# Attention and Mamba state-space layers over a 64 by 64 feature map

A Trainium2 kernel in Tile, and a series of changes to it. Each change is traced through the code, then its result is given.

For each of four images the kernel keeps the feature map `x` in SBUF and runs it through two attention layers and two kinds of Mamba layer. An attention layer normalises strips of eight columns, scans them, projects queries, keys and values, picks windows in `routing`, and then loops in `window_phase` over pairs of windows. TensorE does projections, scores and transposes into PSUM, ScalarE the exponentials and many evictions, VectorE reductions and taps, and GpSimd much of the SBUF elementwise work. The image `vimg` holds the values shifted down nine rows, so that the positional convolution of strip `s` reads rows 8s+8 to 8s+17 and stores its result in rows 8s to 8s+7, where `own_rows` and `project` find it. Tagged tiles with fixed slot counts and tracked data dependences order the engines, inside a section opened with `tc.manual_schedule()`.

## The inputs

The reference program's inputs, by name, type and shape:

~~~text
x: float32 [4, 256, 64, 64]
L0_conv_w1a: float32 [256, 256]
L0_conv_b1a: float32 [256]
L0_conv_w2a: float32 [256, 256]
L0_conv_b2a: float32 [256]
L0_conv_w1b: float32 [256, 256]
L0_conv_b1b: float32 [256]
L0_conv_w2b: float32 [256, 256]
L0_conv_b2b: float32 [256]
L0_conv_qkv_w: float32 [768, 256]
L0_conv_qkv_b: float32 [768]
L0_conv_wo_w: float32 [256, 256]
L0_conv_wo_b: float32 [256]
L0_conv_lepe_w: float32 [256, 1, 3, 3]
L0_conv_lepe_b: float32 [256]
L1_conv_w1a: float32 [256, 256]
L1_conv_b1a: float32 [256]
L1_conv_w2a: float32 [256, 256]
L1_conv_b2a: float32 [256]
L1_conv_w1b: float32 [256, 256]
L1_conv_b1b: float32 [256]
L1_conv_w2b: float32 [256, 256]
L1_conv_b2b: float32 [256]
L1_conv_qkv_w: float32 [768, 256]
L1_conv_qkv_b: float32 [768]
L1_conv_wo_w: float32 [256, 256]
L1_conv_wo_b: float32 [256]
L1_conv_lepe_w: float32 [256, 1, 3, 3]
L1_conv_lepe_b: float32 [256]
L2_conv_pe: float32 [4096, 256]
L2_conv_order: int32 [4096]
L2_conv_norm_w: float32 [256]
L2_conv_norm_b: float32 [256]
L2_conv_in_proj_w: float32 [1024, 256]
L2_conv_conv_w: float32 [512, 4]
L2_conv_conv_b: float32 [512]
L2_conv_x_proj_w: float32 [48, 512]
L2_conv_dt_proj_w: float32 [512, 16]
L2_conv_dt_proj_b: float32 [512]
L2_conv_A_log: float32 [512, 16]
L2_conv_D: float32 [512]
L2_conv_out_proj_w: float32 [256, 512]
L3_conv_ln_g: float32 [256]
L3_conv_ln_b: float32 [256]
L3_conv_ln1_g: float32 [64]
L3_conv_ln1_b: float32 [64]
L3_conv_in_proj_w: float32 [64, 256]
L3_conv_conv_w: float32 [128, 4]
L3_conv_conv_b: float32 [128]
L3_conv_x_proj_w: float32 [128, 36]
L3_conv_dt_proj_w: float32 [4, 128]
L3_conv_dt_proj_b: float32 [128]
L3_conv_A_log: float32 [128, 16]
L3_conv_Dparam: float32 [128]
L3_conv_out_proj_w: float32 [128, 64]
L3_conv_skip_scale: float32 [1]
L3_conv_fc1_w: float32 [64, 256]
L3_conv_fc1_b: float32 [256]
L3_conv_fc2_w: float32 [256, 64]
L3_conv_fc2_b: float32 [64]
L3_conv_outc_w: float32 [256, 256]
L3_conv_bn_g: float32 [256]
L3_conv_bn_b: float32 [256]
L3_conv_bn_m: float32 [256]
L3_conv_bn_v: float32 [256]
~~~

## The kernel

This version passes the check below. Parts that the changes do not touch are left out, as marked.

~~~python
from contextlib import ExitStack
import concourse.bass as bass
import concourse.tile as tile
from concourse import mybir
from concourse.masks import make_identity
from concourse._compat import with_exitstack
F32 = mybir.dt.float32
BF16 = mybir.dt.bfloat16
U32 = mybir.dt.uint32
AF = mybir.ActivationFunctionType
ALU = mybir.AluOpType
AX = mybir.AxisListType
ET = mybir.EngineType
PSUM = bass.MemoryType.PSUM
DRAM = bass.MemoryType.DRAM
P = 128
NB = 4
C = 256
S = 64
T = S * S
NW = 8
NH = 4
TOPK = 4
SCALE = C ** -0.5
DS = 16
NT = 512
NC = 1024
W1A, W2A, W1B, W2B, WQ, WK, WV, WO = (i * C for i in range(8))
B1A, B2A, B1B, B2B, BQ, BK, BV, BO, LEPE_B, LEPE_W = 0, 2, 4, 6, 8, 10, 12, 14, 16, 18
ATT_VEC = LEPE_W + 18
# ... lines 31 to 35 left out
class Net:
    def __init__(self, tc, ctx):
        self.tc = tc
        self.nc = nc = tc.nc
        self.const = const = ctx.enter_context(tc.tile_pool(name="const", bufs=1))
        self.small = ctx.enter_context(tc.tile_pool(name="small", bufs=2))
        self.ident = const.tile([P, P], F32, name="ident")
        make_identity(nc, self.ident)
        self.minus = const.tile([P, P], BF16, name="minus")
        nc.vector.tensor_scalar(self.minus, self.ident, -1.0, None, ALU.mult)
        self.one_ln = const.tile([P, P], F32, name="one_ln")
        nc.vector.memset(self.one_ln, 1.0 / C)
        self.one_gn = const.tile([P, P], F32, name="one_gn")
        nc.vector.memset(self.one_gn, 1.0 / (2 * S * C))
        self.minus_half = const.tile([P, 1], F32, name="minus_half")
        nc.vector.memset(self.minus_half, -0.5)
        self.one_half = const.tile([P, P], F32, name="one_half")
# ... lines 53 to 55 left out
        pick = const.tile([P, DS], F32, name="pick_f")
        nc.vector.tensor_tensor(pick, self.ident[:, 0:DS], self.ident[:, 32 : 32 + DS], ALU.add)
        self.pick = const.tile([P, DS], BF16, name="pick")
        nc.vector.tensor_tensor(self.pick, pick, self.ident[:, 64 : 64 + DS], ALU.add)
        self.eps = const.tile([P, 1], F32, name="eps")
        nc.vector.memset(self.eps, 1e-5)
    def attention_layers(self, x, w_drams, v_drams):
        tc, nc = self.tc, self.nc
        with ExitStack() as ctx:
            wp = ctx.enter_context(tc.tile_pool(name="at_w", bufs=1))
            big = ctx.enter_context(tc.tile_pool(name="at_b", bufs=1))
            norm = ctx.enter_context(tc.tile_pool(name="at_n", bufs=2))
            dram = ctx.enter_context(tc.tile_pool(name="at_d", bufs=1, space=DRAM))
            ctx.enter_context(tc.manual_schedule())
            nc.scalar.preload_act_table_set("exp_and_others")
            y = big.tile([P, 2, S, S], F32, name="att_y")
            ywin = big.tile([P, 2, NW, NW], F32, name="att_ywin")
            vimg = big.tile([P, 2, S + 10, S + 2], F32, name="vimg")
            nc.gpsimd.memset(vimg[:, :, :, 0 : S + 2 : S + 1], 0.0)
            nc.gpsimd.memset(vimg[:, :, S + 9 : S + 10, :], 0.0)
            qbuf = [
                [big.tile([P, 2, NW, 2, 64], F32, name=f"q{i}{m}") for m in range(2)]
# ... lines 78 to 83 left out
            for i in range(2):
                vec = wp.tile([P, ATT_VEC], F32, name=f"att_v{i}")
                nc.sync.dma_start(vec, v_drams[i])
                half_b2b = wp.tile([P, 2], F32, name=f"half_b2b{i}")
                nc.vector.tensor_scalar(half_b2b, vec[:, B2B : B2B + 2], 0.5, None, ALU.mult)
                neg_bq = wp.tile([P, 2], F32, name=f"neg_bq{i}")
                nc.vector.tensor_scalar(neg_bq, vec[:, BQ : BQ + 2], -SCALE, None, ALU.mult)
                layers.append(dict(
                    vec=vec, half_b2b=half_b2b, neg_bq=neg_bq, xn={},
                    w=w_drams[i].rearrange("(k p) n -> p k n", p=P),
                ))
            def load_scan_weights(lay):
                lay["wa"] = wp.tile([P, 2, 4 * C], F32, tag="wa", name="att_wa")
                nc.sync.dma_start(lay["wa"], lay["w"][:, :, 0 : 4 * C])
            def load_attention_weights(lay):
                lay["wb"] = wp.tile([P, 2, 4 * C], F32, tag="wb", name="att_wb")
                nc.sync.dma_start(lay["wb"], lay["w"][:, :, 4 * C :])
            strip = [slice(s * 8, s * 8 + 8) for s in range(NW)]
            def gn(lay, s, psum):
                xs = x.rearrange("p (c h w) -> p c w h", c=2, w=S)[:, :, strip[s], :]
                box = {}
                def wide(t):
                    return t.rearrange("p (o w u) -> p o w u", o=1, u=1).to_broadcast([P, 2, 8, S])
                def columns(tag, part):
                    ps = psum().tile([P, NT], F32, tag="mm", name=f"gn_{tag}")
                    nc.tensor.matmul(
                        ps[:, 0:8], self.one_gn,
                        part.rearrange("p (g o) -> p g o", o=1).to_broadcast([P, 4, 2]),
                        start=True, stop=True,
                    )
                    return ps[:, 0:8]
                def sums():
                    box["s1"] = self.small.tile([P, 4], F32, tag="gn_s1", name="gn_s1")
                    xr = x.rearrange("p (n w) -> p n w", w=S)[:, :, strip[s]]
                    nc.vector.tensor_reduce(
                        box["s1"], xr.rearrange("p n (g t) -> p g n t", t=2), AX.XY, ALU.add
                    )
                def center():
                    pm = columns("pm", box["s1"])
                    mean = self.small.tile([P, 8], F32, tag="gn_mean", name="gn_mean")
                    nc.vector.tensor_copy(mean, pm)
                    lay["xn"][s] = xn = norm.tile([P, 2, 8, S], F32, tag="xn", name="att_xn")
                    nc.gpsimd.tensor_tensor(xn, xs, wide(mean), ALU.subtract)
                def square():
                    sq = norm.tile([P, 2, 8 * S], F32, tag="sq", name="gn_sq", bufs=1)
                    nc.scalar.activation(
                        sq, lay["xn"][s].rearrange("p c w h -> p c (w h)"), AF.Square
                    )
                    box["s2"] = self.small.tile([P, 4], F32, tag="gn_s2", name="gn_s2")
                    nc.vector.tensor_reduce(
                        box["s2"], sq.rearrange("p c (g n) -> p g c n", g=4), AX.XY, ALU.add
                    )
                def scale():
                    pv = columns("pv", box["s2"])
                    rstd = self.small.tile([P, 8], F32, tag="gn_rstd", name="gn_rstd")
                    nc.vector.tensor_scalar(rstd, pv, 1e-5, None, ALU.add)
                    nc.gpsimd.tensor_tensor(
                        rstd, rstd, self.minus_half.to_broadcast([P, 8]), ALU.pow
                    )
                    xn = lay["xn"][s]
                    nc.gpsimd.tensor_tensor(xn, xn, wide(rstd), ALU.mult)
                return sums, center, square, scale
            def conv(psum, w, w0, src, m):
                ps = psum.tile([P, NT], F32, tag="mm", name="conv_ps")
# ... lines 148 to 153 left out
            def lepe(lay, s, psum=None):
                vec = lay["vec"]
                box = {}
                def tap(m, kh, kw):
                    def step():
                        out = acc = vimg[:, m, 8 * s : 8 * s + 8, 1 : S + 1]
                        if psum:
                            if kh == 0 and kw == 0:
                                box[m] = psum.tile([P, NT], F32, tag="lp", name="lp", bufs=1)
                            acc = box[m].rearrange("p (w h) -> p w h", h=S)
                            if kh < 2 or kw < 2:
                                out = acc
                        win = vimg[:, m, 8 * s + 8 + kw : 8 * s + 16 + kw, kh : kh + S]
                        i = LEPE_W + m * 9 + kh * 3 + kw
                        if kh == 0 and kw == 0:
                            nc.vector.tensor_scalar(
                                out, win, vec[:, i : i + 1],
                                vec[:, LEPE_B + m : LEPE_B + m + 1], ALU.mult, ALU.add,
                            )
                        else:
                            nc.vector.scalar_tensor_tensor(
                                out, win, vec[:, i : i + 1], acc, ALU.mult, ALU.add
                            )
                    return step
                return [tap(m, kh, kw) for m in range(2) for kh in range(3) for kw in range(3)]
            kvd = dram.tile([NW * NW, 64, 2 * C], F32, name="kv_dram")
            kvd_w = kvd.rearrange("(a b) p f -> b p a f", b=NW)
            def queries(lay, s, m, psum):
                src = y[:, :, strip[s], :].rearrange("p c w h -> p c (w h)")
                ps = conv(psum, lay["wb"], WQ - 4 * C, src, m)
                q = qbuf[s % 2][m]
                def evict():
                    for h in range(NH):
                        rows = slice(h * 32, h * 32 + 32)
                        b, h2 = divmod(h, 2)
                        nc.scalar.activation(
                            q[rows, b, :, h2, :].rearrange("p w (j i) -> p w j i", i=8),
                            ps[rows].rearrange("p (j w i) -> p w j i", j=8, i=8),
                            AF.Identity, bias=lay["neg_bq"][rows, m : m + 1], scale=-SCALE,
                        )
                def double():
                    for b in range(2):
                        here, there = slice(b * 64, b * 64 + 64), slice(64 - b * 64, 128 - b * 64)
                        nc.sync.dma_start(q[there, b], q[here, b])
                return evict, double
            def scan_phase(lay, work, psum, tail):
                vec = lay["vec"]
                def hidden(name, w0, src, func, bias, scale=1.0):
                    t = work.tile([P, 2, NT], F32, tag=name, name=name, bufs=1)
                    def half(m):
                        ps = conv(psum, lay["wa"], w0, src, m)
                        nc.scalar.activation(t[:, m], ps, func, bias=bias[:, m : m + 1], scale=scale)
                    return t, half
                def scan(s, f, z):
                    nc.vector.tensor_scalar(f, f, 0.5, 0.5, ALU.mult, ALU.add)
                    nc.vector.scalar_tensor_tensor(z, f, 1.0, z, ALU.subtract, ALU.mult)
                    fr = f.rearrange("p c (w h) -> p c w h", h=S)
                    nc.gpsimd.memset(fr[:, 0, :, S - 1 : S], 0.0)
                    nc.gpsimd.memset(fr[:, 1, :, 0:1], 0.0)
                    ys = y[:, :, strip[s], :].rearrange("p c w h -> p c (w h)")
                    nc.vector.tensor_tensor_scan(
# ... lines 215 to 225 left out
                def keys_values(s):
                    src = y[:, :, strip[s], :].rearrange("p c w h -> p c (w h)")
                    vst = work.tile([P, 2, NW, 64], F32, tag="vst", name="vst", bufs=1)
                    for m in range(2):
                        ps = conv(psum, lay["wb"], WV - 4 * C, src, m)
                        img = vimg[:, m, 9 + s * 8 : 17 + s * 8, 1 : S + 1]
                        nc.scalar.activation(
                            img, ps.rearrange("p (w h) -> p w h", h=S), AF.Identity,
                            bias=vec[:, BV + m : BV + m + 1],
                        )
                        nc.gpsimd.tensor_copy(
                            vst[:, m].rearrange("p w (j i) -> p w j i", i=8),
                            img.rearrange("p j (w i) -> p w j i", i=8),
                        )
                    kst = work.tile([P, NW, 2, 64], F32, tag="kst", name="kst", bufs=1)
                    for m in range(2):
                        ps = conv(psum, lay["wb"], WK - 4 * C, src, m)
                        nc.scalar.activation(
                            kst[:, :, m, :].rearrange("p w (j i) -> p w j i", i=8),
                            ps.rearrange("p (j w i) -> p w j i", j=8, i=8), AF.Identity,
                            bias=vec[:, BK + m : BK + m + 1],
                        )
                    for b in range(2):
# ... lines 249 to 252 left out
                    vt = [
                        psum.tile([P, 2, C], F32, tag="vt", name="vt_ps", bufs=2) for i in range(2)
# ... lines 255 to 262 left out
                    vn = work.tile([P, NW // 2, C], F32, tag="vn", name="vn", bufs=1)
# ... lines 264 to 307 left out
            def routing(lay, work, psum):
                qk = []
                for w0, b0 in ((WQ, BQ), (WK, BK)):
                    m_t = work.tile([P, 2, 64], F32, tag="qkwin", name="qkwin", bufs=2)
                    for m in range(2):
                        ps = psum.tile([P, NT], F32, tag="mm", name="win_ps")
                        for k in range(2):
                            c0 = w0 - 4 * C + m * P
                            nc.tensor.matmul(
                                ps[:, 0:64], lay["wb"][:, k, c0 : c0 + P],
                                ywin[:, k].rearrange("p a b -> p (a b)"),
                                start=(k == 0), stop=(k == 1),
                            )
                        nc.scalar.activation(
                            m_t[:, m, :], ps[:, 0:64], AF.Identity,
                            bias=lay["vec"][:, b0 + m : b0 + m + 1], scale=1.0 / 64,
                        )
                    qk.append(m_t)
                ps = psum.tile([P, NT], F32, tag="mm", name="logit_ps")
                for m in range(2):
                    nc.tensor.matmul(
                        ps[0:64, 0:64], qk[0][:, m, :], qk[1][:, m, :],
                        start=(m == 0), stop=(m == 1),
                    )
                logit = self.small.tile([64, 64], F32, tag="logit", name="logit")
                nc.vector.tensor_copy(logit, ps[0:64, 0:64])
                top = self.small.tile([64, 8], F32, tag="top", name="top")
                nc.vector.max(top, logit)
                idx = self.small.tile([64, 8], U32, tag="idx", name="idx")
                nc.vector.max_index(idx, top, logit)
                return idx
            def window_phase(lay, work, psum, idx, nxt):
# ... lines 340 to 342 left out
                def window(i, w):
                    sj, a = divmod(i, 4)
                    return (2 * a + w) * NW + sj
# ... lines 346 to 356 left out
                def gather(i):
                    if i < n_pair:
                        for w, win in enumerate(regs.pop(i)):
                            kv[i, w] = t = work.tile([P, 2, 2 * C], F32, tag="kv", name="kv", bufs=6)
# ... lines 361 to 367 left out
                def scores(i):
                    sj, a = divmod(i, 4)
                    for w in range(2 if i < n_pair else 0):
                        sc[w] = psum.tile([P, 2, 4, P], F32, tag="sc", name="sc", bufs=2)
# ... lines 372 to 383 left out
                def smallest(i, w):
                    if i < n_pair:
                        mn[w] = self.small.tile([P, 4], F32, tag="mn", name="mn", bufs=4)
                        nc.vector.tensor_reduce(
                            mn[w], sc[w].rearrange("p r c n -> p c r n"), AX.XY, ALU.min
                        )
                def exps(i, w, part=range(4)):
                    if i < n_pair:
                        if 0 in part:
                            sm[i, w] = self.small.tile([P, 4], F32, tag="sm", name="sm", bufs=4)
                            pr[i, w] = work.tile([P, 4, 2, 2, 64], F32, tag="pr", name="pr", bufs=2)
                        t = pr[i, w]
                        for cq in part:
                            nc.scalar.activation(
                                t[:, cq].rearrange("p j r t -> p r j t"),
                                sc[w][:, :, cq, :].rearrange("p r (j t) -> p r j t", j=2),
                                AF.Exp, bias=mn[w][:, cq : cq + 1], scale=-1.0,
                                accum_out=sm[i, w][:, cq : cq + 1],
                            )
                def normalise(i, w):
                    if i < n_pair:
                        t, s = pr[i, w], sm.pop((i, w))
                        nc.vector.reciprocal(s, s)
                        t = t.rearrange("p c j r t -> p c (j r t)")
                        nc.gpsimd.tensor_tensor(
                            t, t, s.rearrange("p (a o) -> p a o", o=1).to_broadcast([P, 4, 256]),
                            ALU.mult,
                        )
                pt, pts = {}, {}
                def turn(i, w):
                    pt[w] = [
                        psum.tile([P, 4, P], F32, tag="pt", name="pt_ps", bufs=2) for j in range(2)
                    ]
                    t = pr.pop((i, w))
                    for j in range(2):
                        for cq in range(4):
                            nc.tensor.transpose(
                                pt[w][j][:, cq, :], t[:, cq, j].rearrange("p r t -> p (r t)"),
                                self.ident,
                            )
                    pts[w] = [
                        work.tile([P, 4, P], F32, tag=f"pts{j}", name="pts", bufs=2)
                        for j in range(2)
                    ]
                def turned(w, j):
                    if j == 0:
                        nc.vector.tensor_copy(pts[w][0], pt[w][0])
                    else:
                        nc.scalar.activation(pts[w][1], pt[w][1], AF.Copy)
                def values(i, w):
                    if w == 0:
                        ov[i] = psum.tile([P, 2, 2, 8, 2, 8], F32, tag="ov", name="ov_ps", bufs=1)
                    t = kv.pop((i, w))
                    for m in range(2):
                        for j in range(2):
                            for b in range(2):
                                cq = 2 * m + b
                                c0 = C + cq * 64
                                nc.tensor.matmul(
                                    ov[i][b * 64 : b * 64 + 64, m, :, :, w, :],
                                    t[:, j, c0 : c0 + 64], pts[w][j][:, cq, :],
                                    start=(j == 0), stop=(j == 1),
                                )
                def own_rows(i):
                    if i >= 0:
                        sj, a = divmod(i, 4)
                        for r in range(4):
                            rows = slice(r * 32, r * 32 + 32)
                            out = vimg[rows, :, 8 * sj : 8 * sj + 8, 1 + a * 16 : 17 + a * 16]
                            nc.vector.tensor_tensor(
                                out, ov[i][rows, :, r % 2].rearrange("p m j w i -> p m j (w i)"),
# ... lines 455 to 457 left out
                def project(s, m, psum):
                    src = vimg[:, :, 8 * s : 8 * s + 8, 1 : S + 1]
                    ps = conv(psum, wb, WO - 4 * C, src, m)
                    def add():
                        xs = x.rearrange("p (c h w) -> p c w h", c=2, w=S)[:, m, strip[s], :]
                        nc.vector.scalar_tensor_tensor(
                            xs, ps.rearrange("p (w h) -> p w h", h=S),
                            vec[:, BO + m : BO + m + 1], xs, ALU.add, ALU.add,
                        )
                    return add
# ... lines 468 to 473 left out
                for w in range(2):
                    smallest(0, w)
                    exps(0, w)
                    normalise(0, w)
                taps = lepe(lay, NW - 2) + lepe(lay, NW - 1)
                if nxt:
                    load_scan_weights(nxt)
                    head = [g for s in range(2) for g in gn(nxt, s, lambda: psum)]
                double = None
                for i in range(n_pair):
                    sj, a = divmod(i, 4)
                    add = evict = None
                    gather(i + 2)
                    if double:
                        double()
                        double = None
                    indices(i + 3)
                    scores(i + 1)
                    smallest(i + 1, 0)
                    turn(i, 0)
                    smallest(i + 1, 1)
                    exps(i + 1, 0, (0, 1))
                    turned(0, 0)
                    turned(0, 1)
                    exps(i + 1, 0, (2, 3))
                    own_rows(i - 1)
                    if a == 3 and sj + 2 < NW:
                        evict, double = queries(lay, sj + 2, 0, psum)
                    elif a == 0 and 1 < sj + 1 < NW:
                        evict, double = queries(lay, sj + 1, 1, psum)
                    elif a in (1, 2) and sj:
                        add = project(sj - 1, a - 1, psum)
                    normalise(i + 1, 0)
                    turn(i, 1)
                    exps(i + 1, 1)
                    turned(1, 0)
                    turned(1, 1)
                    if add:
# ... lines 512 to 517 left out
                    for t in taps[4 * i // 3 : 4 * (i + 1) // 3]:
                        t()
                    if nxt and i >= n_pair - 8:
                        head[i - n_pair + 8]()
                def tail(m):
                    def step():
                        if m == 0:
                            own_rows(n_pair - 1)
                        project(NW - 1, m, box["psum"])()
                    return step
                box = {}
                return box, [tail(0), tail(1)]
            load_scan_weights(layers[0])
            with tc.tile_pool(name="at_p0", bufs=2, space=PSUM, reuse_waits="tile") as psum:
                box = {"psum": psum}
                g = [gn(layers[0], s, lambda: box["psum"]) for s in range(2)]
                for step in (g[0][0], g[1][0], g[0][1], g[0][2], g[0][3], g[1][1], g[1][2]):
                    step()
            tail = g[1][3:]
            for i, lay in enumerate(layers):
                with tc.tile_pool(name=f"at_a{i}", bufs=1, reuse_waits="tile") as work, tc.tile_pool(
                    name=f"at_p{i}", bufs=5, space=PSUM, reuse_waits="tile"
                ) as psum:
# ... lines 541 to 543 left out
                    for t in lepe(lay, NW - 3, psum):
                        t()
                with tc.tile_pool(name=f"at_c{i}", bufs=1, reuse_waits="tile") as work, tc.tile_pool(
                    name=f"at_q{i}", bufs=1, space=PSUM, reuse_waits="tile"
                ) as psum:
                    nxt = layers[i + 1] if i + 1 < len(layers) else None
                    box, tail = window_phase(lay, work, psum, idx, nxt)
                    if nxt is None:
                        box["psum"] = psum
                        for t in tail:
                            t()
    def col_stats(self, x, work, psum, tag="sq", bufs=2):
        nc = self.nc
        n_mm = 2 * T // NT
        pm = psum.tile([P, NT], F32, tag="mm", name="cs_pm")
# ... lines 559 to 562 left out
        mean = self.small.tile([P, 32], F32, tag="cs_m", name="cs_m")
        nc.vector.tensor_reduce(
            mean, pm.rearrange("p (n g t) -> p g n t", g=32, t=2), AX.XY, ALU.add
        )
        nc.vector.tensor_scalar(mean, mean, 1.0 / (2 * S), None, ALU.mult)
        neg = self.small.tile([P, 1], F32, tag="cs_a", name="cs_a")
        nc.vector.tensor_reduce(neg, mean, AX.X, ALU.add)
        nc.vector.tensor_scalar(neg, neg, -1.0 / 32, None, ALU.mult)
        pv = psum.tile([P, NT], F32, tag="mm", name="cs_pv")
        for k in range(0, n_mm, 2):
            sq = work.tile([P, 2, NT], F32, tag=tag, name="cs_sq", bufs=bufs)
            nc.scalar.activation(
                sq.rearrange("p a t -> p (a t)"), x[:, k * NT : (k + 2) * NT], AF.Square, bias=neg
            )
            for i in range(2):
                nc.tensor.matmul(
                    pv, self.one_ln, sq[:, i, :], start=(k + i == 0), stop=(k + i == n_mm - 1)
                )
        var = self.small.tile([P, 32], F32, tag="cs_v", name="cs_v")
# ... lines 582 to 584 left out
        dm = self.small.tile([P, 32], F32, tag="cs_d", name="cs_d")
        nc.vector.tensor_scalar(dm, mean, neg, None, ALU.add)
        nc.vector.tensor_tensor(dm, dm, dm, ALU.mult)
        nc.vector.scalar_tensor_tensor(var, var, 1.0 / (2 * S), dm, ALU.mult, ALU.subtract)
        return mean, var
    def scan_blocks(self, blocks, loop, psum, psb, psy):
# ... lines 591 to 594 left out
        def load_c(i):
            if i < len(slots):
                blk, n = slots[i]
                cb[i] = loop.tile([P, NC], F32, tag="cb", name="cb", bufs=4)
                nc.sync.dma_start(cb[i], blk["cd"][n].partition_broadcast(P))
        def spread(i):
            if i < len(slots):
                blk, n = slots[i]
                pb[i] = psb.tile([P, NC], F32, tag="pb", name="pb")
                for ss in halves:
                    nc.tensor.matmul(
                        pb[i][:, ss], self.pick[:, n : n + 1].to_broadcast([P, P]),
                        blk["parts"][:, ss], start=True, stop=True,
                    )
        def decay(i):
            if i < len(slots):
                blk, n = slots[i]
                da[i] = loop.tile([P, NC], F32, tag="da", name="da", bufs=4)
# ... lines 613 to 617 left out
        def finish(blk, step):
# ... lines 619 to 621 left out
            if step in (1, 2):
                ss = halves[step - 1]
                blk["out"] = ps = psum.tile([P, NT], F32, tag="mm", name="fin_ps")
# ... lines 625 to 631 left out
        def gate(blk, half):
            ss = halves[half]
            nc.vector.tensor_tensor(blk["zs"][:, ss], blk["out"], blk["zs"][:, ss], ALU.mult)
# ... lines 635 to 640 left out
        for i, (blk, n) in enumerate(slots):
            nc.vector.tensor_tensor(pb[i], blk["du"], pb[i], ALU.mult)
            h[i] = loop.tile([P, NC], F32, tag="h", name="h", bufs=3)
# ... lines 644 to 646 left out
            hc = loop.tile([P, NC], F32, tag="hc", name="hc", bufs=2)
# ... lines 648 to 656 left out
            if n == 0:
                blk["y"] = psy.tile([P, NC], F32, tag="y", name="y")
# ... lines 659 to 673 left out
    def exp_ln_tables(self):
        self.nc.scalar.preload_act_table_set("natural_log_exp_and_others")
    def rsqrt(self, out, v, bias):
        self.nc.scalar.activation(out, v, AF.Ln, bias=bias)
        self.nc.scalar.activation(out, out, AF.Exp, scale=-0.5)
    def eps_row(self, wp, var):
        row = wp.tile([P, 32, 2], F32, name="eps_row")
# ... lines 681 to 685 left out
    def norm_steps(self, src, dst, erow, gain, shift, work, psum, keep=True):
        nc = self.nc
        box = {}
        def mean():
            box["pm"] = pm = psum.tile([P, NT], F32, tag="mm", name="ln_pm")
            for c in range(2):
                nc.tensor.matmul(pm, self.one_ln, src()[:, c, :], start=(c == 0), stop=(c == 1))
        def center():
# ... lines 694 to 698 left out
            box["sq"] = sq = (
                work.tile([P, 2, NT], F32, tag="sq", name="ln_sq") if keep else src()
            )
            nc.scalar.activation(sq, dst, AF.Square)
        def deviation():
            pv = psum.tile([P, NT], F32, tag="mm", name="ln_pv")
# ... lines 705 to 707 left out
            box["rs"] = rs = work.tile([P, NT], F32, tag="rs", name="ln_rs")
# ... lines 709 to 726 left out
    def scan_consts(self, wp, al, d):
        nc = self.nc
        nb = d.shape[1]
        a_neg = wp.tile([P, nb, DS], F32, name="a_neg")
        nc.scalar.activation(a_neg, al.rearrange("p (b n) -> p b n", n=DS), AF.Exp)
        nc.vector.tensor_scalar(a_neg, a_neg, -1.0, None, ALU.mult)
        diag_d = wp.tile([P, nb, P], F32, name="diag_d")
# ... lines 734 to 736 left out
    def delta_steps(self, blk, wdt, dtb, work, psum):
        nc = self.nc
        def proj(s):
            if s == 0:
                for key in ("delta", "du"):
                    blk[key] = work.tile([P, NC], F32, tag=key, name=key)
            ps = psum.tile([P, NT], F32, tag="mm", name="dt_ps")
# ... lines 744 to 750 left out
        def add():
            nc.vector.scalar_tensor_tensor(
                blk["delta"], blk["du"], 0.0, blk["delta"], ALU.max, ALU.add
            )
        def times_u():
            nc.gpsimd.tensor_tensor(blk["du"], blk["delta"], blk["u"], ALU.mult)
        return lambda: proj(0), lambda: proj(NT), add, times_u
    def table(self, bct, parts, s, psum, project):
        nc = self.nc
        ss = slice(s * NT, s * NT + NT)
        ps = psum.tile([P, NT], F32, tag="mm", name="x_ps")
# ... lines 762 to 769 left out
    def fold_taps(self, wxi, win, cw, loop, n):
        nc = self.nc
        cwb = loop.tile([P, NC], F32, tag="cb", name="cwb", bufs=4)
# ... lines 773 to 778 left out
    def mamba_layer(self, x, pe_dram, w_in, w_cw, w_x, w_dt, w_out, v_dram):
        tc, nc = self.tc, self.nc
        ND = 4
        with ExitStack() as ctx:
            wp = ctx.enter_context(tc.tile_pool(name="m2_w", bufs=1))
            work = ctx.enter_context(tc.tile_pool(name="m2_a", bufs=2))
            loop = ctx.enter_context(tc.tile_pool(name="m2_b", bufs=2))
            dram = ctx.enter_context(tc.tile_pool(name="m2_d", bufs=2, space=DRAM))
            psum = ctx.enter_context(tc.tile_pool(name="m2_p", bufs=2, space=PSUM))
            psb = ctx.enter_context(tc.tile_pool(name="m2_q", bufs=2, space=PSUM))
            psy = ctx.enter_context(tc.tile_pool(name="m2_y", bufs=1, space=PSUM))
            ctx.enter_context(tc.manual_schedule())
            self.exp_ln_tables()
            vec = wp.tile([P, M2_VEC], F32, name="m2_v")
            nc.sync.dma_start(vec, v_dram)
            wz = wp.tile([P, 2, ND * P], F32, name="m2_wz")
            nc.sync.dma_start(wz, w_in.rearrange("(k p) n -> p k n", p=P)[:, :, ND * P :])
            wx = wp.tile([P, ND, P], F32, name="m2_wx")
            nc.sync.dma_start(wx, w_x.rearrange("(k p) n -> p k n", p=P))
            wdt = wp.tile([P, ND * P], F32, name="m2_wdt")
            nc.sync.dma_start(wdt, w_dt)
            wout = wp.tile([P, ND, C], F32, name="m2_wout")
            nc.sync.dma_start(wout, w_out.rearrange("(k p) n -> p k n", p=P))
            win = loop.tile([P, 2, NT], F32, tag="cb", name="m2_win", bufs=4)
            nc.sync.dma_start(win, w_in.rearrange("(k p) n -> p k n", p=P)[:, :, 0 : ND * P])
            wxi = wp.tile([P, 2, 4, ND * P], F32, name="m2_wxi")
# ... lines 805 to 809 left out
            state = wp.tile([P, ND, DS], F32, name="m2_state")
            mean, var = self.col_stats(x, work, psum, "xn", 2)
            erow = self.eps_row(wp, var)
            dev = wp.tile([P, 32, 2], F32, name="m2_dev")
# ... lines 814 to 829 left out
            def begin(k):
                chunks[k]["xn"] = xn = work.tile([P, 2, NC + 3], F32, tag="xn", name="m2_xn")
                self.halo(xn, chunks[k - 1]["xn"] if k else None)
            def norm(k, s, tag="pe", bufs=1):
                box = {}
                t0 = k * NC + s * NT
                def load():
                    box["pe"] = pe = work.tile([P, 2, NT], F32, tag=tag, name="m2_pe", bufs=bufs)
                    nc.sync.dma_start(pe, pe_c[:, :, t0 : t0 + NT])
# ... lines 839 to 842 left out
                def add():
                    xs = x.rearrange("p (c t) -> p c t", c=2)[:, :, t0 : t0 + NT]
                    nc.gpsimd.tensor_tensor(box["pe"], box["pe"], xs, ALU.add)
# ... lines 846 to 850 left out
            def in_u(k, d, s, i):
                def step():
                    chunk = chunks[k]
                    if s == 0 and i == 0:
                        chunk["u"][d] = work.tile([P, NC], F32, tag="u", name="m2_u", bufs=5)
                        chunk["blocks"][d]["u"] = chunk["u"][d]
                    if i == 0:
                        chunk["ps"] = psum.tile([P, NT], F32, tag="mm", name="u_ps")
                    c = i // 2
                    for j in range(i % 2 * 2, i % 2 * 2 + 2):
                        nc.tensor.matmul(
                            chunk["ps"], wxi[:, c, j, d * P : (d + 1) * P],
                            chunk["xn"][:, c, s * NT + j : s * NT + j + NT],
                            start=(c == 0 and j == 0), stop=(c == 1 and j == 3),
                        )
                    if i == 3:
                        nc.scalar.activation(
                            chunk["u"][d][:, s * NT : s * NT + NT], chunk["ps"], AF.Identity,
                            bias=vec[:, M2_CB + d : M2_CB + d + 1],
                        )
# ... lines 871 to 875 left out
            def in_z(k, d, s):
                def step():
                    blk = chunks[k]["blocks"][d]
                    if s == 0:
                        blk["zs"] = work.tile([P, NC], F32, tag="zs", name="m2_zs", bufs=5)
                    ps = psum.tile([P, NT], F32, tag="mm", name="z_ps")
                    for c in range(2):
                        nc.tensor.matmul(
                            ps, wz[:, c, d * P : (d + 1) * P],
                            chunks[k]["xn"][:, c, 3 + s * NT : 3 + s * NT + NT],
                            start=(c == 0), stop=(c == 1),
                        )
                    nc.scalar.activation(blk["zs"][:, s * NT : s * NT + NT], ps, AF.Copy)
                return step
            def silu(*what):
                def step():
                    for k, d, key in what:
                        t = chunks[k]["blocks"][d][key]
                        nc.scalar.activation(t, t, AF.Silu)
                    self.exp_ln_tables()
                return step
            def x_proj(k, s):
                def project(ps, ss):
                    for d in range(ND):
                        nc.tensor.matmul(
                            ps, wx[:, d, :], chunks[k]["u"][d][:, ss], start=(d == 0),
                            stop=(d == ND - 1),
                        )
                def step():
                    first = chunks[k]["blocks"][0]
                    if s == 0:
                        bct = work.tile([P, NC], F32, tag="bct", name="m2_bct", bufs=1)
                        parts = work.tile([P, NC], BF16, tag="parts", name="m2_parts")
                        cd = dram.tile([DS, NC], F32, tag="cd", name="m2_cd")
                        for blk in chunks[k]["blocks"]:
                            blk["bct"], blk["parts"], blk["cd"] = bct, parts, cd
                    self.table(first["bct"], first["parts"], s, psum, project)
                    if s == 1:
                        nc.sync.dma_start(first["cd"], first["bct"][DS : 2 * DS, :])
# ... lines 915 to 920 left out
            def out_proj(k, s, m):
                box = {}
                def proj(i):
                    if i == 0:
                        box["ps"] = psum.tile([P, NT], F32, tag="mm", name="out_ps")
# ... lines 926 to 931 left out
                def add():
                    t0 = m * T + k * NC + s * NT
                    nc.vector.tensor_tensor(
                        x[:, t0 : t0 + NT], box["ps"], x[:, t0 : t0 + NT], ALU.add
                    )
# ... lines 937 to 947 left out
            for k in range(n_chunk):
                more = k + 1 < n_chunk
                bg = [blk["bg"] for blk in chunks[k]["blocks"]]
                def put(d, where, steps):
                    for i, f in zip(where, steps):
                        bg[d].setdefault(i, []).append(f)
# ... lines 954 to 987 left out
    def later(self, make, n):
        box = []
        def step(i):
            def run():
                if not box:
                    box.extend(make())
                box[i]()
            return run
        return [step(i) for i in range(n)]
    def grouped_mamba_layer(self, x, ws_dram, outc_dram, v_dram, out_b):
        tc, nc = self.tc, self.nc
        w_in, w_cw, w_x, w_dt, w_out, w_f1, w_f2 = ws_dram
        with ExitStack() as ctx:
            wp = ctx.enter_context(tc.tile_pool(name="m3_w", bufs=1))
            work = ctx.enter_context(tc.tile_pool(name="m3_a", bufs=2))
            loop = ctx.enter_context(tc.tile_pool(name="m3_b", bufs=2))
            dram = ctx.enter_context(tc.tile_pool(name="m3_d", bufs=2, space=DRAM))
            psum = ctx.enter_context(tc.tile_pool(name="m3_p", bufs=2, space=PSUM))
            psb = ctx.enter_context(tc.tile_pool(name="m3_q", bufs=2, space=PSUM))
            psy = ctx.enter_context(tc.tile_pool(name="m3_y", bufs=1, space=PSUM))
            ctx.enter_context(tc.manual_schedule())
            self.exp_ln_tables()
            vec = wp.tile([P, M3_VEC], F32, name="m3_v")
            nc.sync.dma_start(vec, v_dram)
            wz = wp.tile([P, 2, P], F32, name="m3_wz")
            win = loop.tile([P, 2, P], F32, tag="cb", name="m3_win", bufs=4)
            wf1 = wp.tile([P, 2, 2 * P], F32, name="m3_wf1")
            wout = wp.tile([P, 2, P], F32, name="m3_wout")
            wf2 = wp.tile([P, 2, 2, P], F32, name="m3_wf2")
# ... lines 1017 to 1025 left out
            wx = wp.tile([P, P], F32, name="m3_wx")
            nc.sync.dma_start(wx, w_x)
            wdt = wp.tile([P, P], F32, name="m3_wdt")
            nc.sync.dma_start(wdt, w_dt)
            woc = wp.tile([P, 2, C], F32, name="m3_woc")
            nc.sync.dma_start(woc, outc_dram.rearrange("(k p) n -> p k n", p=P))
            wxi = wp.tile([P, 2, 4, P], F32, name="m3_wxi")
# ... lines 1033 to 1037 left out
            skip = wp.tile([P, P], F32, name="m3_skip")
            nc.vector.tensor_scalar(skip, self.ident, vec[:, M3_SK : M3_SK + 1], None, ALU.mult)
            for g in range(2):
                r = slice(g * 64, g * 64 + 64)
                wm = self.small.tile([P, 1], F32, tag="wm", name="wm")
# ... lines 1043 to 1045 left out
            f1b = wp.tile([P, 2], F32, name="m3_f1b")
            pf = psum.tile([P, NT], F32, tag="mm", name="pf")
# ... lines 1048 to 1057 left out
            bns = wp.tile([P, 2], F32, name="m3_bns")
            self.rsqrt(bns, vec[:, M3_BV : M3_BV + 2], self.eps)
            nc.vector.tensor_tensor(bns, bns, vec[:, M3_BG : M3_BG + 2], ALU.mult)
            bnb = wp.tile([P, 2], F32, name="m3_bnb")
            nc.vector.tensor_tensor(bnb, bns, vec[:, M3_BM : M3_BM + 2], ALU.mult)
            nc.vector.tensor_tensor(bnb, vec[:, M3_BB : M3_BB + 2], bnb, ALU.subtract)
            state = wp.tile([P, 4, DS], F32, name="m3_state")
# ... lines 1065 to 1075 left out
            def begin(k):
                chunks[k]["xn"] = xn = work.tile([P, 2, NC + 3], F32, tag="xn", name="m3_xn")
                self.halo(xn, chunks[k - 1]["xn"] if k else None)
            def norm(k, s):
                t0 = k * NC + s * NT
                xs = x.rearrange("p (c t) -> p c t", c=2)[:, :, t0 : t0 + NT]
# ... lines 1082 to 1086 left out
            def prep(k, q, also):
# ... lines 1088 to 1091 left out
                def in_u(s, i):
                    if s == 0 and i == 0:
                        blk["u"] = work.tile([P, NC], F32, tag="u", name="m3_u")
                    if i == 0:
                        box["ps"] = psum.tile([P, NT], F32, tag="mm", name="u_ps")
# ... lines 1097 to 1111 left out
                def x_proj(s):
                    if s == 0:
                        blk["bct"] = work.tile([P, NC], F32, tag="bct", name="m3_bct", bufs=1)
                        blk["parts"] = work.tile([P, NC], BF16, tag="parts", name="m3_parts")
                        blk["cd"] = dram.tile([DS, NC], F32, tag="cd", name="m3_cd")
# ... lines 1117 to 1128 left out
            def in_z(k, q):
                def step():
                    c, g = divmod(q, 2)
                    blk = chunks[k]["blocks"][q]
                    blk["zs"] = work.tile([P, NC], F32, tag="zs", name="m3_zs", bufs=5)
                    for s in range(0, NC, NT):
                        ps = psum.tile([P, NT], F32, tag="mm", name="z_ps")
                        nc.tensor.matmul(
                            ps, wz[:, g, :], chunks[k]["xn"][:, c, 3 + s : 3 + s + NT],
                            start=True, stop=True,
                        )
                        nc.scalar.activation(blk["zs"][:, s : s + NT], ps, AF.Copy)
                return step
            def silu_z(k, q):
                zs = chunks[k]["blocks"][q]["zs"]
                nc.scalar.activation(zs, zs, AF.Silu)
            def mlp(k, c, s):
                ss = slice(s * NT, s * NT + NT)
                box = {}
                def out_proj():
                    ps = psum.tile([P, NT], F32, tag="mm", name="m_ps")
# ... lines 1150 to 1154 left out
                    box["sq"] = sq = work.tile([P, 2, NT], F32, tag="sq", name="m_sq")
                    nc.scalar.activation(sq[:, 0, :], ps, AF.Square)
                    nc.scalar.activation(sq[:, 1, :], ps, AF.Copy)
                def deviation():
                    pv = psum.tile([P, NT], F32, tag="mm", name="m_pv")
                    nc.tensor.matmul(pv, self.one_half, box["sq"][:, 0, :], start=True, stop=True)
                    box["rs"] = rs = work.tile([P, NT], F32, tag="rs", name="m_rs")
# ... lines 1162 to 1165 left out
                def fc1():
                    box["hid"] = hid = work.tile([P, 4, NT], F32, tag="hid", name="hid", bufs=1)
                    for i in range(4):
                        g, f = divmod(i, 2)
                        ps = psum.tile([P, NT], F32, tag="mm", name="f1_ps")
# ... lines 1171 to 1175 left out
                def fc2(first):
                    if first:
                        if s == 0:
                            chunks[k]["xo", c] = work.tile([P, NC], F32, tag="xo", name="m3_xo")
                        box["ps"] = psum.tile([P, NT], F32, tag="mm", name="f2_ps")
# ... lines 1181 to 1196 left out
            def out_conv(k, s):
                chunks[k]["yo", s] = []
                for m in range(2):
                    ps = psum.tile([P, NT], F32, tag="mm", name="oc_ps")
# ... lines 1201 to 1205 left out
                    yo = work.tile([P, NT], F32, tag="yo", name="m3_yo", bufs=4)
# ... lines 1207 to 1214 left out
            def out(k, s, m):
                def step():
                    yo = chunks[k]["yo", s][m]
                    t0 = k * NC + s
                    xs = x[:, m * T + t0 : m * T + t0 + NT]
                    nc.gpsimd.tensor_tensor(yo, xs, yo, ALU.add)
                    nc.sync.dma_start(out_b[m * P : (m + 1) * P, t0 : t0 + NT], yo)
# ... lines 1222 to 1229 left out
            for k in range(n_chunk):
                more = k + 1 < n_chunk
                blocks = chunks[k]["blocks"]
                def put(q, where, steps):
                    for i, f in zip(where, steps):
                        blocks[q]["bg"].setdefault(i, []).append(f)
# ... lines 1236 to 1278 left out
def net_kernel(ctx, tc, a, out):
    net = Net(tc, ctx)
    nc = tc.nc
    xp = ctx.enter_context(tc.tile_pool(name="x", bufs=1))
    x_dram = a["x"]
    for b in range(NB):
        x = xp.tile([P, 2 * T], F32, name="x")
# ... lines 1286 to 1298 left out
    def cols(v):
        v = v.reshape(-1, P, *v.shape[1:])
        return np.moveaxis(v, 0, 1).reshape(P, -1)
    def twice(v):
        return np.concatenate([v, v]).reshape(P, 1)
# ... lines 1304 to 1320 left out
    def dt_rows(w):
        zero = np.zeros((P, w.shape[1]), np.float32)
        return np.concatenate([zero[:48], w, zero[: P - 48 - len(w)]])
# ... lines 1324 to 1341 left out
def kernel(**inputs):
# ... lines 1343 to 1348 left out
    for name, v in _layout(inputs).items():
        arrays[f"in_{name}_dram"] = v
        args[name] = nc.dram_tensor(
            f"in_{name}_dram", v.shape, _mybir.dt.from_np(v.dtype), kind="ExternalInput"
        ).ap()
    out = nc.dram_tensor("out_0_dram", (NB, C, T), F32, kind="ExternalOutput").ap()
# ... lines 1355 to 1359 left out
~~~

## The check

Each version is built for the chip and then run in the instruction-level simulator with its race detector on. The run must end, and the outputs must be finite and agree with the reference within bounds. A version can fail by a data race (a PSUM bank conflict among them), a semaphore race, a deadlock, NaN or inf, wrong values, a read of memory that it has not written, or a refusal by the build. The simulator fills memory that was never written with NaN and refuses most reads of bytes that still belong to an earlier tile. Tile gives a tile its slot at its first write; tiles of one tag take their slots in the order in which the code first writes them, while other ready work may be reordered; a deadlock over slots is found when the kernel is built.

## Change 1, to the kernel above

~~~diff
--- before.py
+++ after.py
@@ -151,14 +151,24 @@
                         start=(k == 0), stop=(k == 1),
                     )
                 return ps
-            def lepe(lay, s, psum=None):
-                vec = lay["vec"]
-                box = {}
+            def lepe(lay, s, psum=None, pool=False):
+                vec, box, steps = lay["vec"], {}, []
                 def tap(m, kh, kw):
+                    lep = vimg[:, m, 8 * s : 8 * s + 8, 1 : S + 1]
+                    win = vimg[:, m, 8 * s + 8 + kw : 8 * s + 16 + kw, kh : kh + S]
+                    i = LEPE_W + m * 9 + kh * 3 + kw
+                    w, first = vec[:, i : i + 1], kh == 0 and kw == 0
+                    eng = nc.gpsimd if pool else nc.vector
+                    def product():
+                        both = norm.tile([P, 2, 8, S], F32, tag="sq", name="tap", bufs=1)
+                        box[m] = both[:, m]
+                        eng.tensor_scalar(box[m], win, w, None, ALU.mult)
+                    def add():
+                        eng.tensor_tensor(lep, lep, box[m], ALU.add)
                     def step():
-                        out = acc = vimg[:, m, 8 * s : 8 * s + 8, 1 : S + 1]
+                        out = acc = lep
                         if psum:
-                            if kh == 0 and kw == 0:
+                            if first:
                                 box[m] = psum.tile([P, NT], F32, tag="lp", name="lp", bufs=1)
                             acc = box[m].rearrange("p (w h) -> p w h", h=S)
                             if kh < 2 or kw < 2:
@@ -541,7 +551,7 @@
                     box["psum"] = psum
                     scan_phase(lay, work, psum, tail)
                     idx = routing(lay, work, psum)
-                    for t in lepe(lay, NW - 3, psum):
+                    for t in lepe(lay, NW - 3, psum)[:9]:
                         t()
                 with tc.tile_pool(name=f"at_c{i}", bufs=1, reuse_waits="tile") as work, tc.tile_pool(
                     name=f"at_q{i}", bufs=1, space=PSUM, reuse_waits="tile"
~~~

This change gives `lepe` a `pool` flag and the helpers `product` and `add`, which nothing calls, and runs only the first nine of the steps that `lepe(lay, NW - 3, psum)` returns. Two things are to be checked: whether both channel halves of strip `NW - 3` in `vimg` receive all their taps before `own_rows` adds to them, and whether `step` still binds its own `win` and `i` before using them.

The comprehension that `lepe` returns has `m` outermost, so entries 0 to 8 are `m = 0` and entries 9 to 17 are `m = 1`. With `s = NW - 3 = 5` the taps read rows 48 to 57 of `vimg` and store rows 40 to 47. Entries 0 to 7 gather in the PSUM tile `lp`, and entry 8 stores the sum. The slice `[:9]` ends there, so the bias, the products and the final store of `vimg[:, 1, 40:48, 1:65]` are not issued.

Those rows keep what `keys_values` wrote through `img`: row 40 from strip 3 and rows 41 to 47 from strip 4. The taps in `window_phase` write rows 48 to 63 and do not touch them. `own_rows` adds attention to raw values, and `project` for strip 5 takes both halves of `vimg` and adds into `x` at w = 40 to 47.

For the second place, `step` still assigns `win` and `i` itself before its calls, and `lep` and `first` are bound in `tap`. That holds. The data stay finite, but half of strip 5 lacks its convolution.

Verdict: it gives wrong values.

Result: the version gave wrong values.

~~~text
output 0 (4, 256, 64, 64): relative error 7.315e-02 (under 2e-2 is asked for); farthest at (0, 238, 52, 44): -0.4854375720024109 for 0.7291491627693176
~~~

## Change 2, to the kernel above

~~~diff
--- before.py
+++ after.py
@@ -151,31 +151,38 @@
                         start=(k == 0), stop=(k == 1),
                     )
                 return ps
-            def lepe(lay, s, psum=None):
-                vec = lay["vec"]
-                box = {}
+            def lepe(lay, s, psum=None, pool=False):
+                vec, box, steps = lay["vec"], {}, []
                 def tap(m, kh, kw):
+                    lep = vimg[:, m, 8 * s : 8 * s + 8, 1 : S + 1]
+                    win = vimg[:, m, 8 * s + 8 + kw : 8 * s + 16 + kw, kh : kh + S]
+                    i = LEPE_W + m * 9 + kh * 3 + kw
+                    w, first = vec[:, i : i + 1], kh == 0 and kw == 0
+                    eng = nc.gpsimd if pool else nc.vector
+                    def apart():
+                        both = norm.tile([P, 2, 8, S], F32, tag="sq", name="tap", bufs=1)
+                        box[m] = both[:, m]
+                        eng.tensor_scalar(box[m], win, w, None, ALU.mult)
+                        eng.tensor_tensor(lep, lep, box[m], ALU.add)
                     def step():
-                        out = acc = vimg[:, m, 8 * s : 8 * s + 8, 1 : S + 1]
+                        out = acc = lep
                         if psum:
-                            if kh == 0 and kw == 0:
+                            if first:
                                 box[m] = psum.tile([P, NT], F32, tag="lp", name="lp", bufs=1)
                             acc = box[m].rearrange("p (w h) -> p w h", h=S)
                             if kh < 2 or kw < 2:
                                 out = acc
-                        win = vimg[:, m, 8 * s + 8 + kw : 8 * s + 16 + kw, kh : kh + S]
-                        i = LEPE_W + m * 9 + kh * 3 + kw
-                        if kh == 0 and kw == 0:
-                            nc.vector.tensor_scalar(
-                                out, win, vec[:, i : i + 1],
-                                vec[:, LEPE_B + m : LEPE_B + m + 1], ALU.mult, ALU.add,
-                            )
+                        if first:
+                            bias = vec[:, LEPE_B + m : LEPE_B + m + 1]
+                            eng.tensor_scalar(out, win, w, bias, ALU.mult, ALU.add)
                         else:
-                            nc.vector.scalar_tensor_tensor(
-                                out, win, vec[:, i : i + 1], acc, ALU.mult, ALU.add
-                            )
-                    return step
-                return [tap(m, kh, kw) for m in range(2) for kh in range(3) for kw in range(3)]
+                            eng.scalar_tensor_tensor(out, win, w, acc, ALU.mult, ALU.add)
+                    return apart if pool and not first else step
+                for m in range(2):
+                    for kh in range(3):
+                        for kw in range(3):
+                            steps.append(tap(m, kh, kw))
+                return steps
             kvd = dram.tile([NW * NW, 64, 2 * C], F32, name="kv_dram")
             kvd_w = kvd.rearrange("(a b) p f -> b p a f", b=NW)
             def queries(lay, s, m, psum):
@@ -475,7 +482,9 @@
                     smallest(0, w)
                     exps(0, w)
                     normalise(0, w)
-                taps = lepe(lay, NW - 2) + lepe(lay, NW - 1)
+                for t in lepe(lay, NW - 3)[9:]:
+                    t()
+                taps = [t for s in (NW - 2, NW - 1) for t in lepe(lay, s, pool=True)]
                 if nxt:
                     load_scan_weights(nxt)
                     head = [g for s in range(2) for g in gn(nxt, s, lambda: psum)]
@@ -505,9 +514,10 @@
                         add = project(sj - 1, a - 1, psum)
                     normalise(i + 1, 0)
                     turn(i, 1)
-                    exps(i + 1, 1)
+                    exps(i + 1, 1, (0, 1))
                     turned(1, 0)
                     turned(1, 1)
+                    exps(i + 1, 1, (2, 3))
                     if add:
                         add()
                     normalise(i + 1, 1)
@@ -541,7 +551,7 @@
                     box["psum"] = psum
                     scan_phase(lay, work, psum, tail)
                     idx = routing(lay, work, psum)
-                    for t in lepe(lay, NW - 3, psum):
+                    for t in lepe(lay, NW - 3, psum)[:9]:
                         t()
                 with tc.tile_pool(name=f"at_c{i}", bufs=1, reuse_waits="tile") as work, tc.tile_pool(
                     name=f"at_q{i}", bufs=1, space=PSUM, reuse_waits="tile"
~~~

This change moves the second nine taps of strip `NW - 3` into `window_phase`, puts the last two strips' taps on GpSimd as a product and an addition, and splits `exps(i + 1, 1)`. Two things are to be checked: whether strip `NW - 3` gets each tap once before strip `NW - 2` overwrites rows it reads, and whether `tap` and `gn_sq` can share the one `sq` slot.

With `s = 5` the taps read rows 48 to 57 of `vimg` and store rows 40 to 47. The list has `m` outermost, so `[:9]` after `routing` covers `m = 0` through `lp`, and `[9:]` in `window_phase` covers `m = 1` in place on VectorE: entry 9 stores product plus bias, eight more accumulate. Each tap is issued once. Strip 6 overwrites rows 48 to 55 inside the loop, which follows both, and `own_rows` reaches strip 5 at iteration 21.

`apart` requests the `sq` tile, writes the product and reads it in the addition within one call; `square` likewise writes and reduces `gn_sq` within one call. Both tiles take 4096 bytes per partition. No call ends with the slot's last reader unissued, so each new owner waits on earlier work alone. Product and addition use the same partitions, which the Trainium skill's "GPSIMD Engine Reference" assigns to the same core.

The split `exps(i + 1, 1)` requests `sm` and `pr` in its first part and fills all four columns before `normalise(i + 1, 1)`.

Verdict: it passes the check.

Result: the version passed the check.

## Change 3, on top of change 2

~~~diff
--- before.py
+++ after.py
@@ -159,10 +159,11 @@
                     i = LEPE_W + m * 9 + kh * 3 + kw
                     w, first = vec[:, i : i + 1], kh == 0 and kw == 0
                     eng = nc.gpsimd if pool else nc.vector
-                    def apart():
+                    def product():
                         both = norm.tile([P, 2, 8, S], F32, tag="sq", name="tap", bufs=1)
                         box[m] = both[:, m]
                         eng.tensor_scalar(box[m], win, w, None, ALU.mult)
+                    def add():
                         eng.tensor_tensor(lep, lep, box[m], ALU.add)
                     def step():
                         out = acc = lep
@@ -177,11 +178,11 @@
                             eng.tensor_scalar(out, win, w, bias, ALU.mult, ALU.add)
                         else:
                             eng.scalar_tensor_tensor(out, win, w, acc, ALU.mult, ALU.add)
-                    return apart if pool and not first else step
+                    return [product, add] if pool and not first else [step]
                 for m in range(2):
                     for kh in range(3):
                         for kw in range(3):
-                            steps.append(tap(m, kh, kw))
+                            steps += tap(m, kh, kw)
                 return steps
             kvd = dram.tile([NW * NW, 64, 2 * C], F32, name="kv_dram")
             kvd_w = kvd.rearrange("(a b) p f -> b p a f", b=NW)
@@ -525,7 +526,7 @@
                         evict()
                     values(i, 0)
                     values(i, 1)
-                    for t in taps[4 * i // 3 : 4 * (i + 1) // 3]:
+                    for t in taps[5 * i // 2 : 5 * (i + 1) // 2]:
                         t()
                     if nxt and i >= n_pair - 8:
                         head[i - n_pair + 8]()
~~~

This change splits `apart` into separate list entries `product` and `add`, and issues the longer `taps` list at five entries per two iterations. Two things are to be checked: whether no `square` from `head` claims the single `sq` slot between a `product` and its `add` in a way that closes a wait cycle, and whether all entries run before `own_rows` reaches their strip.

Each strip and `m` now gives one `step` and eight pairs of `product` and `add`: 17 entries, 68 in all. The last group begins at 51, so from 52 on even entries are `product`. With 64 windows, two to a pair, `n_pair` is 32. Iteration 26 runs entries 65 and 66, ending on a `product` that holds the only `sq` slot, and then calls `head[2]`, the first `square`.

The activation of `square` waits for that slot, which entry 67, the `add`, frees. GpSimd meets it in iteration 27, behind `normalise(28, 0)` and `normalise(28, 1)`. Those need the exponentials of pair 28, which ScalarE holds behind `square`. `tc.manual_schedule()` by its name leaves the order to the code, and the Trainium skill's "PSUM — Partial Sum Buffer" calls these engine queues strict FIFO, so the circle closes. `turned(0, 1)` is stuck behind that activation and `turned(0, 0)` behind the `tensor_reduce` of `square` on VectorE, so the two `pt` slots and then the six `kv` slots stay held.

By count the second place holds: strip 6's 34 entries end in iteration 13 and strip 7's in 27, before `own_rows` at 25 and 29. The build stops at the first.

Verdict: it deadlocks.

Result: the version deadlocked.

~~~text
DeadlockException: Deadlock detected!
Tile x_24315 (needed by I-24316, InstDMACopy from kernel.py::1298) is waiting for a slot of tag 'x' (without tag= or offset=, a tile's tag is its name) of pool 'x' (bufs=1); all of that tag's slots are held by x_87.
Tile gn_sq_4617 (needed by I-4618, InstActivation from kernel.py::129) is waiting for a slot of tag 'sq' of pool 'at_n' (bufs=1); all of that tag's slots are held by tap_4615.
Tile pt_ps_4697 (needed by I-4699, InstMatmult from kernel.py::428) is waiting for a slot of tag 'pt' of pool 'at_q0' (bufs=2); all of that tag's slots are held by pt_ps_4669, pt_ps_4670.
[cut]
~~~

## Change 4, to the kernel above

~~~diff
--- before.py
+++ after.py
@@ -515,7 +515,7 @@
                         evict()
                     values(i, 0)
                     values(i, 1)
-                    for t in taps[4 * i // 3 : 4 * (i + 1) // 3]:
+                    for t in taps[2 * i : 2 * i + 2]:
                         t()
                     if nxt and i >= n_pair - 8:
                         head[i - n_pair + 8]()
~~~

This change issues the entries of `taps` two per iteration of the `window_phase` loop in place of four per three iterations. Two things are to be checked: whether the slices run every tap exactly once and in order before `own_rows` reaches strips `NW - 2` and `NW - 1`, and whether the `vimg` rows overwritten at the earlier iterations have no reader still to come.

`taps` holds 18 entries for strip 6 and then 18 for strip 7. The slices `taps[2 * i : 2 * i + 2]` meet without gap or overlap, so entries 0 to 17 run in iterations 0 to 8, entries 18 to 35 in iterations 9 to 17, and later slices are empty. With 64 windows in pairs the loop has 32 iterations, enough for all of them. `own_rows(i - 1)` first touches strip 6 for pair 24 in iteration 25, and strip 7 for pair 28 in iteration 29, so every tap has been issued by then.

Strip 6 overwrites rows 48 to 55 of `vimg` from iteration 0 on. Strip 5's taps read rows 48 to 57, and their loop after `routing` is issued before `window_phase` is called. Strip 7 overwrites rows 56 to 63 from iteration 9 on, and strip 6, which reads rows 56 to 65, has its last tap in iteration 8. Up to iteration 17, `own_rows` and `project` work on strips 0 to 4, which end at row 39. The taps accumulate in place with `psum=None`, so no slot is requested, and all of them stay on VectorE in list order.

Verdict: it passes the check.

Result: the version passed the check.

## Change 5, on top of change 2

~~~diff
--- before.py
+++ after.py
@@ -514,10 +514,9 @@
                         add = project(sj - 1, a - 1, psum)
                     normalise(i + 1, 0)
                     turn(i, 1)
-                    exps(i + 1, 1, (0, 1))
+                    exps(i + 1, 1)
                     turned(1, 0)
                     turned(1, 1)
-                    exps(i + 1, 1, (2, 3))
                     if add:
                         add()
                     normalise(i + 1, 1)
~~~

This change issues all four parts of `exps(i + 1, 1)` before `turned(1, 0)` and `turned(1, 1)`, where two parts previously followed them. Two things are to be checked: whether every column of `pr` and `sm` is written before `normalise(i + 1, 1)` reads it, and whether the slots of `pr`, `pt` and `pts` are released without a wait cycle in this order.

`exps(i + 1, 1)` uses the default `part=range(4)`. As 0 is in it, `sm` and `pr` are requested once, and the loop writes `t[:, cq]` and column `cq` of `sm` for all four `cq`. `normalise(i + 1, 1)` stands later in the iteration, so its reciprocal and its GpSimd multiply read four written columns.

`pr` has two slots. On entry to iteration `i` they hold pairs `(i, 0)` and `(i, 1)`; `turn(i, 0)` is the last reader of the first, and `turn(i, 1)` of the second, whose slot `exps(i + 1, 1)` takes. The two `pt` slots that `turn(i, 1)` needs are freed by `turned(0, 0)` on VectorE and `turned(0, 1)` on ScalarE, both issued before these exponentials.

The four activations read `sc[1]` and `mn[1]`, write their own tiles, and use nothing from `turned(1, 0)` or `turned(1, 1)`. Those copies need `turn(i, 1)` and a slot of `pts0` or `pts1`, two each, freed by `values(i - 1, 1)` in the iteration before. Every wait points to work issued earlier, so moving two activations ahead of the copies closes no circle.

Verdict: it passes the check.

Result: the version passed the check.
